# A change to a kernel

A Trainium2 kernel in raw Bass. Each change is traced through the code before it is run; then its result is given, and at the end why.

## The inputs

From the reference program:

~~~python
kernel_name = 'mk_xattn_ffn_d4_seqx_r4_8193b8'
~~~

The reference program's inputs, by name, type and shape:

~~~text
x: float32 [8, 512, 256]
ctx_1024: float32 [8, 512, 256]
L0_xattn_Wq: float32 [256, 256]
L0_xattn_bq: float32 [256]
L0_xattn_Wk: float32 [256, 256]
L0_xattn_bk: float32 [256]
L0_xattn_Wv: float32 [256, 256]
L0_xattn_bv: float32 [256]
L0_xattn_Wo: float32 [256, 256]
L0_xattn_bo: float32 [256]
L0_ffn_Wq: float32 [256, 256]
L0_ffn_bq: float32 [256]
L0_ffn_Wk: float32 [256, 256]
L0_ffn_bk: float32 [256]
L0_ffn_Wv: float32 [256, 256]
L0_ffn_bv: float32 [256]
L0_ffn_Wp: float32 [256, 256]
L0_ffn_bp: float32 [256]
L0_ffn_Wr: float32 [15, 256]
L0_ffn_br: float32 [15]
L0_ffn_Ws: float32 [2, 256]
L0_ffn_bs: float32 [2]
L0_ffn_temperature: float32 [16, 1, 1]
L0_ffn_query_embedding: float32 [16, 1, 16]
L1_xattn_wq: float32 [256, 256]
L1_xattn_bq: float32 [256]
L1_xattn_wk: float32 [256, 256]
L1_xattn_bk: float32 [256]
L1_xattn_wv: float32 [256, 256]
L1_xattn_bv: float32 [256]
L1_xattn_wo: float32 [256, 256]
L1_xattn_bo: float32 [256]
L1_ffn_w_fc: float32 [1024, 256]
L1_ffn_b_fc: float32 [1024]
L1_ffn_w_proj: float32 [256, 1024]
L1_ffn_b_proj: float32 [256]
L2_xattn_Wq: float32 [256, 256]
L2_xattn_bq: float32 [256]
L2_xattn_Wk: float32 [256, 256]
L2_xattn_bk: float32 [256]
L2_xattn_Wv: float32 [256, 256]
L2_xattn_bv: float32 [256]
L2_xattn_Wp: float32 [256, 256]
L2_xattn_bp: float32 [256]
L2_ffn_W1: float32 [1024, 256]
L2_ffn_b1: float32 [1024]
L2_ffn_W2: float32 [256, 1024]
L2_ffn_b2: float32 [256]
L3_xattn_Wq: float32 [256, 1024]
L3_xattn_Wk: float32 [256, 1024]
L3_xattn_Wv: float32 [256, 1024]
L3_xattn_Wk_ip: float32 [256, 1024]
L3_xattn_Wv_ip: float32 [256, 1024]
L3_xattn_Wk_ap: float32 [256, 1024]
L3_xattn_Wv_ap: float32 [256, 1024]
L3_xattn_Wo: float32 [1024, 256]
L3_xattn_bo: float32 [256]
L3_xattn_rel_k: float32 [33, 64]
L3_xattn_rel_v: float32 [33, 64]
L3_xattn_alpha: float32 []
L3_xattn_beta: float32 []
L3_ffn_Wg: float32 [8, 256, 256]
L3_ffn_Wu: float32 [8, 256, 256]
L3_ffn_Wd: float32 [8, 256, 256]
L3_ffn_Wr: float32 [256, 8]
L3_ffn_temperature: float32 [1]
~~~

## The kernel

This version passes the check below. Parts that the changes do not touch are left out, as marked.

~~~python
from contextlib import ExitStack
import concourse.bass as bass
from concourse import mybir
F32 = mybir.dt.float32
BF16 = mybir.dt.bfloat16
U32 = mybir.dt.uint32
ALU = mybir.AluOpType
ACT = mybir.ActivationFunctionType
AX = mybir.AxisListType
P = 128
SEQS = 8
S = 512
D = 256
TILES = S // P
C = D // P
# ... lines 16 to 33 left out
    def sb(self, name, shape, dt):
        return self.stack.enter_context(self.nc.sbuf_tensor(f"{self.name}_{name}", shape, dt))
    def ps(self, name, shape, dt):
        return self.stack.enter_context(self.nc.psum_tensor(f"{self.name}_{name}", shape, dt))
    def sem(self, name):
        self.sems.append(self.nc.alloc_semaphore(f"{self.name}_{name}"))
        return self.sems[-1]
# ... lines 41 to 44 left out
        self.number, self.parity, self.later = number, number % 2, number > 0
        self.there = 0 <= number < ITEMS
        self.layer, self.seq = number // SEQS, number % SEQS
        self.cross = self.layer != 1
        self.kind = "cross" if self.cross else "mixture"
# ... lines 50 to 56 left out
    def rows(self, x_sb, t, n):
        return x_sb[:, self.seq * TILES + t:self.seq * TILES + t + n, :]
STEPS = 32
def rounds(steps):
    for number in range(-2, ITEMS + 1):
# ... lines 62 to 74 left out
    if what in ("k", "xnT", "q", "qT"):
# ... lines 76 to 78 left out
    if what in ("hT", "gates", "y") or (what, c) == ("raw", 3):
# ... lines 80 to 85 left out
    x_sb, ident, identb, own_rows = G["x"], G["ident"], G["identb"], G["own"]
# ... lines 87 to 89 left out
        more = {"bq": [P, D], "qe": [P, C], "temp": [P, C], "wgate": [P, C, 17], "bgate": [P, TILES, 17]}
# ... lines 91 to 94 left out
        stats = ph.sb("stats", [P, TILES, 6], F32)
        wait_spot = ph.sb("wait_spot", [P, 1], F32)
        mv = ph.sb("mv", [P, TILES, 2], F32)
        vareps = ph.sb("vareps", [P, TILES], F32)
        rstd = ph.sb("rstd", [P, TILES], F32)
        xn = ph.sb("xn", [P, TILES, D], F32)
        xnT = ph.sb("xnT", [P, C, S], F32)
# ... lines 102 to 139 left out
        ps_t = ph.ps("ps_t", [P, S], F32)
        weights_in = {layer: ph.sem(f"{layer}_weights_in") for layer in LAYERS}
# ... lines 142 to 144 left out
        bn_done, stats_ready, vareps_ready, rstd_ready, xn_ready, biased = (
            ph.sem("bn_done"), ph.sem("stats_ready"), ph.sem("vareps_ready"), ph.sem("rstd_ready"),
            ph.sem("xn_ready"), ph.sem("biased"))
# ... lines 148 to 236 left out
                nc.gpsimd.tensor_tensor(vareps[:], mv[:, :, 1], G["eps"][:].broadcast_to([P, TILES]),
                                        ALU.add).then_inc(vareps_ready, 1)
                pool.wait_ge(vareps_ready, q.count(1, 1))
                nc.gpsimd.tensor_tensor(rstd[:], vareps[:], G["neghalf"][:].broadcast_to([P, TILES]),
                                        ALU.pow).then_inc(rstd_ready, 1)
# ... lines 242 to 261 left out
                nc.gpsimd.tensor_tensor(rnorm[:], qlen[:], G["neghalf"][:].broadcast_to([P, TILES * HEADS]),
                                        ALU.pow).then_inc(rnorm_ready, 1)
# ... lines 264 to 316 left out
            def moments(q):
                dve.wait_ge(bn_done, q.count(TILES, TILES))
                V.memset(wait_spot[:], 0.0)
                for t in range(TILES):
                    V.bn_aggr(mv[:, t, :], stats[:, t, :]).then_inc(stats_ready, 1)
            def normalised(q, tiles):
                if tiles[0] == 0:
                    dve.wait_ge(rstd_ready, q.count(1, 1))
                for t in tiles:
                    V.tensor_scalar(xn[:, t, :], q.rows(x_sb, t, 1).rearrange("p a d -> p (a d)"),
                                    mv[:, t, 0:1], rstd[:, t:t + 1], ALU.subtract, ALU.mult).then_inc(xn_ready, 1)
# ... lines 328 to 582 left out
            def turned(src, c):
                for t in range(TILES):
                    i = nc.tensor.transpose(ps_t[:, t * P:(t + 1) * P], src[:, t, c * P:(c + 1) * P], ident[:])
                return i
            def projected(w, c, moving):
                for ci in range(C):
                    i = nc.tensor.matmul(ps_t[:], w[:, ci, c * P:(c + 1) * P], moving[:, ci, :],
                                         start=(ci == 0), stop=(ci == C - 1))
                return i
# ... lines 592 to 677 left out
def build(nc, T, phases):
    with ExitStack() as st:
        G = {
            "x": st.enter_context(nc.sbuf_tensor("x_res", [P, SEQS * TILES, D], F32)),
            "ident": st.enter_context(nc.sbuf_tensor("ident", [P, P], F32)),
            "identb": st.enter_context(nc.sbuf_tensor("identb", [P, P], BF16)),
            "own": st.enter_context(nc.sbuf_tensor("own", [P, 4, P], F32)),
            "neghalf": st.enter_context(nc.sbuf_tensor("neghalf", [P, 1], F32)),
            "eps": st.enter_context(nc.sbuf_tensor("eps", [P, 1], F32)),
            "one": st.enter_context(nc.sbuf_tensor("one", [P, 1], F32)),
# ... lines 688 to 706 left out
        for f, name, kind in PHASES:
# ... lines 708 to 718 left out
    def __init__(self, ph, turned=F32, width=1):
        self.stats = ph.sb("stats", [P, TILES, 6], F32)
        self.wait_spot = ph.sb("wait_spot", [P, 1], F32)
        self.mv = ph.sb("mv", [P, TILES, 2], F32)
        self.vareps = ph.sb("vareps", [P, TILES], F32)
        self.rstd = ph.sb("rstd", [P, TILES], F32)
        self.xn = ph.sb("xn", [P, TILES, D], F32)
        self.bn_done, self.stats_ready = ph.sem("bn_done"), ph.sem("stats_ready")
        self.ve_ready, self.rstd_ready, self.xn_ready = ph.sem("ve_ready"), ph.sem("rstd_ready"), ph.sem("xn_ready")
    def moments(self, nc, dve, G, seq):
        x_sb = G["x"]
        for t in range(TILES):
            nc.vector.bn_stats(self.stats[:, t, :], x_sb[:, bass.ds(seq * TILES + t, 1), :]
                               .rearrange("p a d -> p (a d)")).then_inc(self.bn_done, 1)
        dve.wait_ge(self.bn_done, seq * TILES + TILES)
        nc.vector.memset(self.wait_spot[:], 0.0)
        for t in range(TILES):
            nc.vector.bn_aggr(self.mv[:, t, :], self.stats[:, t, :]).then_inc(self.stats_ready, 1)
    def normalised(self, nc, dve, G, seq):
        dve.wait_ge(self.rstd_ready, seq + 1)
        for t in range(TILES):
            i = nc.vector.tensor_scalar(self.xn[:, t, :], G["x"][:, bass.ds(seq * TILES + t, 1), :]
                                        .rearrange("p a d -> p (a d)"), self.mv[:, t, 0:1],
                                        self.rstd[:, t:t + 1], ALU.subtract, ALU.mult)
        i.then_inc(self.xn_ready, 1)
    def deviation(self, nc, pool, G, seq):
        pool.wait_ge(self.stats_ready, seq * TILES + TILES)
        nc.gpsimd.tensor_tensor(self.vareps[:], self.mv[:, :, 1], G["eps"][:].broadcast_to([P, TILES]),
                                ALU.add).then_inc(self.ve_ready, 1)
        pool.wait_ge(self.ve_ready, seq + 1)
        nc.gpsimd.tensor_tensor(self.rstd[:], self.vareps[:], G["neghalf"][:].broadcast_to([P, TILES]),
                                ALU.pow).then_inc(self.rstd_ready, 1)
def over_sequences(engine, body):
    with engine.Fori(0, SEQS - 1) as seq:
        body(seq, True)
    body(SEQS - 1, False)
# ... lines 755 to 758 left out
HID = 1024
def quantised_ffn(nc, T, G, name, kind):
    x_sb, ident, identb = G["x"], G["ident"], G["identb"]
    FB = HID // BLOCK
    KB = D // BLOCK
    KH = HID // P
    with Phase(nc, name) as ph:
        nm = Norm(ph)
# ... lines 767 to 791 left out
        ps_h = ph.ps("ps_h", [P, 2, HID], F32)
        ps_t = ph.ps("ps_t", [P, 2, KH, P], BF16)
        ps_y = ph.ps("ps_y", [P, 2, 512], F32)
        weights_in, w_step, w_quant = ph.sem("weights_in"), ph.sem("w_step"), ph.sem("w_quant")
# ... lines 796 to 798 left out
        h_ps, hg_ready, hmag_ready, hsum_ready = (ph.sem("h_ps"), ph.sem("hg_ready"), ph.sem("hmag_ready"),
                                                  ph.sem("hsum_ready"))
        h_step, hq_ready, hqT_ps, hqT_ready = (ph.sem("h_step"), ph.sem("hq_ready"), ph.sem("hqT_ps"),
                                               ph.sem("hqT_ready"))
        y_ps, x_done, biased = ph.sem("y_ps"), ph.sem("x_done"), ph.sem("biased")
        W = T[name]
# ... lines 805 to 815 left out
            def body(seq, more):
                pool.wait_ge(nm.xn_ready, seq + 1)
                xs = x_sb[:, bass.ds(seq * TILES, TILES), :]
                nc.gpsimd.tensor_tensor(xs, xs, bpr[:].unsqueeze(1).broadcast_to([P, TILES, D]),
                                        ALU.add).then_inc(biased, 1)
                for t in range(TILES):
                    pool.wait_ge(hmag_ready, seq * TILES + t + 1)
                    nc.gpsimd.tensor_tensor(blocks(hsum[:, t % 2]), blocks(hg[:, t % 2]),
                                            hmag[:, t % 2].unsqueeze(2).broadcast_to([P, FB, BLOCK]),
                                            ALU.add).then_inc(hsum_ready, 1)
                    if more and t == 0:
                        nm.deviation(nc, pool, G, seq + 1)
# ... lines 828 to 942 left out
            def turned(seq, t):
                act.wait_ge(hqT_ps, seq * TILES + t + 1)
                nc.scalar.copy(hqT[:, t % 2], ps_t[:, t % 2]).then_inc(hqT_ready, 1)
            def body(seq, more):
                gelu(seq, 2)
                turned(seq, 0)
                gelu(seq, 3)
                turned(seq, 1)
                turned(seq, 2)
                if more:
                    inputs_turned(seq + 1)
                turned(seq, 3)
                if more:
                    gelu(seq + 1, 0)
                    gelu(seq + 1, 1)
# ... lines 958 to 962 left out
        def _(pe):
# ... lines 964 to 985 left out
            def hidden(seq, t):
# ... lines 987 to 1011 left out
            def body(seq, more):
# ... lines 1013 to 1038 left out
def feature_attention(nc, T, G, name, kind):
    x_sb, ident = G["x"], G["ident"]
    H8 = P // HD
    with Phase(nc, name) as ph:
        nm = Norm(ph)
        wq = ph.sb("wq", [P, C, D], F32)
# ... lines 1045 to 1051 left out
        xnT = ph.sb("xnT", [P, C, S], F32)
# ... lines 1053 to 1065 left out
        weights_in, kv_free, kv_here = ph.sem("weights_in"), ph.sem("kv_free"), ph.sem("kv_here")
        xnT_ps, xnT_ready, kv_ps, q_ps = ph.sem("xnT_ps"), ph.sem("xnT_ready"), ph.sem("kv_ps"), ph.sem("q_ps")
# ... lines 1068 to 1071 left out
        hT_ps, hT_ready, y_ps, x_done, biased = (ph.sem("hT_ps"), ph.sem("hT_ready"), ph.sem("y_ps"),
                                                 ph.sem("x_done"), ph.sem("biased"))
        set_up = ph.sem("set_up")
        W = T[name]
# ... lines 1076 to 1087 left out
        def _(pool):
# ... lines 1089 to 1092 left out
            def body(seq, more):
                if more:
                    nm.deviation(nc, pool, G, seq + 1)
                pool.wait_ge(nm.xn_ready, seq + 1)
                xs = x_sb[:, bass.ds(seq * TILES, TILES), :]
                nc.gpsimd.tensor_tensor(xs, xs, bo[:].unsqueeze(1).broadcast_to([P, TILES, D]),
                                        ALU.add).then_inc(biased, 1)
            over_sequences(pool, body)
        @block.vector
        def _(dve):
# ... lines 1103 to 1167 left out
            def body(seq, more):
# ... lines 1169 to 1178 left out
                dve.wait_ge(y_ps, seq + 1)
                dve.wait_ge(biased, seq + 1)
                xs = x_sb[:, bass.ds(seq * TILES, TILES), :]
                nc.vector.tensor_tensor(xs, xs, ps_b[:].rearrange("p a (b d) -> p (a b) d", b=2),
                                        ALU.add).then_inc(x_done, 1)
                if more:
                    queries_divided(seq + 1)
            dve.sem_inc(x_done, 1)
# ... lines 1187 to 1191 left out
            dve.wait_ge(x_done, SEQS + 1)
        @block.scalar
        def _(act):
            def turned(seq):
                act.wait_ge(xnT_ps, seq + 1)
                nc.scalar.copy(xnT[:], ps_c[:]).then_inc(xnT_ready, 1)
# ... lines 1198 to 1203 left out
            def body(seq, more):
                act.wait_ge(qT_ps, seq + 1)
                nc.scalar.copy(qT[:], ps_b[:]).then_inc(qT_ready, 1)
                if more:
                    key_exponentials(seq + 1)
                    turned(seq + 1)
                act.wait_ge(hT_ps, seq + 1)
                nc.scalar.copy(hT[:], ps_c[:]).then_inc(hT_ready, 1)
                if more:
                    query_exponentials(seq + 1)
# ... lines 1214 to 1218 left out
        def _(pe):
            pe.wait_ge(weights_in, 16 * NW)
# ... lines 1221 to 1227 left out
            def turn(seq):
                pe.wait_ge(nm.xn_ready, seq + 1)
                for c in range(C):
                    for t in range(TILES):
                        i = nc.tensor.transpose(ps_c[:, c, t * P:(t + 1) * P], nm.xn[:, t, c * P:(c + 1) * P],
                                                ident[:])
                i.then_inc(xnT_ps, 1)
            def queries(seq):
                pe.wait_ge(xnT_ready, seq + 1)
# ... lines 1237 to 1242 left out
            def body(seq, more):
# ... lines 1244 to 1252 left out
                pe.wait_ge(x_done, seq + 1)
# ... lines 1254 to 1273 left out
                for c in range(C):
                    for t in range(TILES):
                        i = nc.tensor.transpose(ps_c[:, c, t * P:(t + 1) * P], htok[:, t, c * P:(c + 1) * P],
                                                ident[:])
# ... lines 1278 to 1284 left out
                                             hT[:, c, t * P:(t + 1) * P], wo[:, c, :],
                                             start=(c == 0), stop=(c == C - 1))
                i.then_inc(y_ps, 1)
            turn(0)
            keys_values(0)
            pe.wait_ge(kv_ps, 1)
            pe.sem_inc(kv_free, 1)
            queries(0)
            over_sequences(pe, body)
MAGIC = 1.5 * 2.0 ** 23
# ... lines 1295 to 1455 stand in the diff
GOLDEN_LOWER = 0.5 - 0.28768207245178085
GOLDEN_UPPER = 0.5
def routed_ffn(nc, T, G, name, kind):
    x_sb, ident = G["x"], G["ident"]
    E = EXPERTS
    with Phase(nc, name) as ph:
        nm = Norm(ph)
        wg = ph.sb("wg", [P, C, E * EI], F32)
        wu = ph.sb("wu", [P, C, E * EI], F32)
# ... lines 1465 to 1470 left out
        xnT = ph.sb("xnT", [P, C, S], F32)
# ... lines 1472 to 1478 left out
        ps_y = ph.ps("ps_y", [P, 2, 512], F32)
        ps_x = ph.ps("ps_x", [P, 2, 512], F32)
        weights_in, set_up = ph.sem("weights_in"), ph.sem("set_up")
        xnT_ps, xnT_ready, r_ps, r_step, r_exp1, r_exp2 = (ph.sem("xnT_ps"), ph.sem("xnT_ready"), ph.sem("r_ps"),
                                                           ph.sem("r_step"), ph.sem("r_exp1"), ph.sem("r_exp2"))
        gu_ps, act_ready, h_ready, y_ps, y_taken = (ph.sem("gu_ps"), ph.sem("act_ready"), ph.sem("h_ready"),
                                                    ph.sem("y_ps"), ph.sem("y_taken"))
        r_exp1s, weights_ready = ph.sem("r_last"), ph.sem("weights_ready")
        experts_in = [ph.sem("first_experts_in"), ph.sem("last_experts_in")]
        W = T[name]
# ... lines 1489 to 1491 left out
        def _(sp):
            for dst, key in ((wr, "wr"), (temp, "temp"), (earlier, "earlier")):
                sp.dma_start(dst[:], W[key]).then_inc(weights_in, 16)
            for half in range(2):
                cols, chunks = slice(half * E * EI // 2, (half + 1) * E * EI // 2), slice(half * E, (half + 1) * E)
                sp.dma_start(wg[:, :, cols], W["wg"][:, :, cols]).then_inc(experts_in[half], 16)
                sp.dma_start(wu[:, :, cols], W["wu"][:, :, cols]).then_inc(experts_in[half], 16)
                sp.dma_start(wd[:, chunks], W["wd"][:, chunks]).then_inc(experts_in[half], 16)
        @block.gpsimd
        def _(pool):
            def body(seq, more):
                if more:
                    nm.deviation(nc, pool, G, seq + 1)
# ... lines 1505 to 1507 left out
        def _(dve):
            nm.moments(nc, dve, G, 0)
            nm.normalised(nc, dve, G, 0)
            dve.wait_ge(weights_in, 16 * NW)
            nc.vector.reciprocal(rtemp[:], temp[:]).then_inc(set_up, 1)
# ... lines 1513 to 1515 left out
            def routing(seq):
# ... lines 1517 to 1559 left out
                V.tensor_reduce(one["osum"][:], r["out"][:], AX.X, ALU.add).then_inc(r_exp1s, 1)
# ... lines 1561 to 1563 left out
                V.reciprocal(one["ro"][:], one["osum"][:]).then_inc(r_exp1s, 1)
                dve.wait_ge(r_exp1s, seq * 4 + 4)
            def routed(seq):
                dve.wait_ge(r_exp1s, seq * 4 + 4)
                V.tensor_tensor(r["weights"][:], r["out"][:], one["ro"][:].unsqueeze(2)
                                .broadcast_to([P, TILES, E]), ALU.mult).then_inc(weights_ready, 1)
            def gated(seq, e, hc):
                n = 2 * e + hc
                dve.wait_ge(act_ready, seq * 2 * E + n + 1)
                V.tensor_tensor(h[:, e % 2, hc], act_g[:, n % 2], ps_gu[:, n % 2, 1], ALU.mult
                                ).then_inc(h_ready, 1)
            def summed(seq, e, tiles):
                for t in tiles:
                    n = TILES * e + t
                    dve.wait_ge(y_ps, seq * E * TILES + n + 1)
                    if e >= 1:
                        dve.wait_ge(y_taken, seq * E * TILES + n - TILES + 1)
                    xt = x_sb[:, bass.ds(seq * TILES + t, 1), :].rearrange("p a d -> p (a d)")
                    V.scalar_tensor_tensor(out=xt, in0=ps_y[:, n % 2, 0:D], scalar=r["weights"][:, t, e:e + 1],
                                           in1=xt, op0=ALU.mult, op1=ALU.add).then_inc(y_taken, 1)
            def body(seq, more):
# ... lines 1585 to 1605 left out
        def _(act):
            act.wait_ge(set_up, 2)
            def turned(seq):
                act.wait_ge(xnT_ps, seq + 1)
                nc.scalar.copy(xnT[:], ps_x[:]).then_inc(xnT_ready, 1)
# ... lines 1611 to 1622 left out
            def body(seq, more):
                for n in range(2, 2 * E):
                    silu(seq, n)
                if more:
                    turned(seq + 1)
                    router_exponentials(seq + 1)
                    for n in range(2):
                        act.wait_ge(h_ready, seq * 2 * E + 2 * E + n - 1)
                        silu(seq + 1, n)
# ... lines 1632 to 1637 left out
        def _(pe):
            pe.wait_ge(weights_in, 16 * NW)
            def turn(seq):
                pe.wait_ge(nm.xn_ready, seq + 1)
                for c in range(C):
                    for t in range(TILES):
                        i = nc.tensor.transpose(ps_x[:, c, t * P:(t + 1) * P], nm.xn[:, t, c * P:(c + 1) * P],
                                                ident[:])
                i.then_inc(xnT_ps, 1)
# ... lines 1647 to 1672 left out
            def body(seq, more):
# ... lines 1674 to 1701 left out
def streams_weights(nc, stack):
    shapes = {"wq": [P, C, 1024], **{f"w{a}{s}": [P, C, 1024] for a in "kv" for s in range(3)}, "wo": [P, 8, D]}
    return {k: stack.enter_context(nc.sbuf_tensor(f"streams_{k}", shape, F32)) for k, shape in shapes.items()}
class Seq:
# ... lines 1706 to 1713 left out
    def rows(self, x_sb, t, n):
        return x_sb[:, bass.ds(self.count(TILES, t), n), :]
# ... lines 1716 to 1725 left out
    for what, c in FILLS[p]:
# ... lines 1727 to 1753 left out
    for seq in range(SEQS):
# ... lines 1755 to 1757 left out
def streams_attention(nc, T, G, name, kind):
    x_sb, ident = G["x"], G["ident"]
    SCALE = DIMH ** -0.5
    with Phase(nc, name) as ph:
        nm = Norm(ph)
        ahead = G["streams"]
        wq, wo = ahead["wq"], ahead["wo"]
# ... lines 1765 to 1774 left out
        xnT = ph.sb("xnT", [P, C, S], F32)
# ... lines 1776 to 1792 left out
        ps = ph.ps("ps", [P, 8, 512], F32)
        SB, TB, OB, PJ = 0, 4, 6, 7
        weights_in, rel_zeroed, tanh_done, set_up = (ph.sem("weights_in"), ph.sem("rel_zeroed"), ph.sem("tanh_done"),
                                                     ph.sem("set_up"))
        kv_here, kvm_zeroed, kvm_ready = ph.sem("kv_here"), ph.sem("kvm_zeroed"), ph.sem("kvm_ready")
        in_bank = {w: ph.sem(f"{w}_ps") for w in (*FILL_PER, "X")}
        taken = {w: ph.sem(f"{w}_taken") for w in (*FILL_PER, "X")}
# ... lines 1800 to 1806 left out
        rs_ready, biased = ph.sem("rs_ready"), ph.sem("biased")
        W = T[name]
# ... lines 1809 to 1879 left out
        def _(dve):
# ... lines 1881 to 1932 left out
            def evict(q, g, what, c, first):
# ... lines 1934 to 1951 left out
                elif what == "Y":
# ... lines 1953 to 1956 left out
                    xs = mine.rows(x_sb, 2 * c, 2)
# ... lines 1958 to 1984 left out
        def _(act):
# ... lines 1986 to 1988 left out
            def evict(q, g, what, c, first):
# ... lines 1990 to 1995 left out
                elif what == "V":
                    if not (first and gd < 2):
                        act.wait_ge(pv_done, q.count(LAST, PAIRS * (gd - 1)))
                    if c == 0:
                        nc.scalar.activation(v[gd % 2][:, 0], ps[:, PJ, 0:GH * DIMH], ACT.Identity, scale=fac[:, 0:1])
                        i = nc.scalar.activation(v[gd % 2][:, 1], ps[:, PJ, GH * DIMH:], ACT.Identity,
                                                 scale=fac[:, 1:2])
# ... lines 2003 to 2010 left out
            def exps(q, n, first):
# ... lines 2012 to 2014 left out
                for e in range(2):
                    for s, (a, b) in enumerate(SEGMENTS):
                        i = nc.scalar.activation(pexp[:, n % 4, e, a:b], ps[:, SB + 2 * (n % 2) + e, a:b], ACT.Exp,
                                                 bias=nmax[:, n % 4, s, e:e + 1], accum_out=sums[:, n % 4, s, e:e + 1])
                i.then_inc(exp_done, 1)
            def turned(q, m, e, first):
                act.wait_ge(pt_ps, q.count(2 * LAST, 2 * m + e + 1))
                if e == 0 and not (first and m < 2):
                    act.wait_ge(pv_done, q.count(LAST, m - 1))
                nc.scalar.copy(pT[:, m % 2, e], ps[:, TB + e]).then_inc(pt_ready, 1)
# ... lines 2025 to 2051 left out
        def _(pe):
# ... lines 2053 to 2055 left out
            def fill(q, g, p, slot, what, c, first, last):
# ... lines 2057 to 2066 left out
                elif what == "Q":
                    pe.wait_ge(taken["X"], mine.count(2, 2))
# ... lines 2069 to 2124 left out
            def turn(q, m, e, first):
                pe.wait_ge(p_ready, q.count(2 * LAST, 2 * m + e + 1))
                if not (first and m == 0):
                    pe.wait_ge(pt_ready, q.count(2 * LAST, 2 * m + e - 1))
                for kt in range(TILES):
                    i = nc.tensor.transpose(ps[:, TB + e, kt * P:(kt + 1) * P], pexp[:, m % 4, e, kt * P:(kt + 1) * P],
                                            ident[:])
                i.then_inc(pt_ps, 1)
# ... lines 2133 to 2151 left out
            def steps(q, g, first, last):
                for p in range(PAIRS):
# ... lines 2154 to 2157 left out
                    for k, (w, c) in enumerate(due):
                        if k == 0:
                            fill(q, g, p, k, w, c, first, last)
                    if g >= 0 and there(n - 2, first, last):
                        turn(q, n - 2, 0, first)
                        turn(q, n - 2, 1, first)
                    if g >= 0 and there(n - 3, first, last):
                        values(q, n - 3, first)
                    for k, (w, c) in enumerate(due):
# ... lines 2167 to 2169 left out
def more_arrays(A, arrays, chunked, columns, rows):
# ... lines 2171 to 2176 left out
    arrays["L1f.bpr"] = rows(A["L1_ffn_b_proj"])
    arrays["L2x.wq"] = chunked(A["L2_xattn_Wq"].T)
    arrays["L2x.wkv"] = chunked(np.concatenate([A["L2_xattn_Wk"].T, A["L2_xattn_Wv"].T], 1))
    arrays["L2x.wo"] = chunked(A["L2_xattn_Wp"].T)
    arrays["L2x.bqk"] = np.stack([rows(A["L2_xattn_bq"]), rows(A["L2_xattn_bk"])], 1)
    arrays["L2x.bv"] = rows(A["L2_xattn_bv"])
    arrays["L2x.bo"] = rows(A["L2_xattn_bp"])
    eye8 = np.eye(8, dtype=np.float32)
    arrays["L2x.mask"] = np.concatenate([np.kron(eye8, np.ones((16, 16), np.float32)),
                                         np.kron(eye8, np.ones((16, 1), np.float32))], 1)
# ... lines 2187 to 2193 stand in the diff
        arrays[f"L3x.wv{s}"] = chunked(A["L3_xattn_Wv" + end])
    arrays["L3x.wo"] = chunked(A["L3_xattn_Wo"])
    arrays["L3x.bo"] = rows(A["L3_xattn_bo"])
    relk = np.zeros((128, 2 * REL + 1), np.float32)
    relk[0:DIMH, 0:REL] = relk[DIMH:, REL:2 * REL] = A["L3_xattn_rel_k"].T
    relk[:, 2 * REL] = np.tile(A["L3_xattn_rel_k"][0], 2)
    arrays["L3x.relk"] = relk
    relv = np.zeros((128, 128), np.float32)
    relv[0:REL, 0:DIMH] = relv[DIMH:DIMH + REL, DIMH:2 * DIMH] = A["L3_xattn_rel_v"]
    arrays["L3x.relv"] = relv
# ... lines 2204 to 2206 left out
    arrays["L3x.gains"] = rows(np.stack([A["L3_xattn_alpha"], A["L3_xattn_beta"]]))
    masks = np.zeros((128, 3), np.float32)
    for s, (a, b) in enumerate(SEGMENTS):
# ... lines 2210 to 2215 left out
    arrays["L3f.temp"] = rows(A["L3_ffn_temperature"])
    arrays["L3f.earlier"] = rows(np.tril(np.ones((8, 8), np.float32), -1))
def more_scratch(nc, T):
    T["rel_scratch"] = nc.dram_tensor("rel_scratch", (P, GH, SKEW), F32, kind="Internal").ap()
    T["prob_scratch"] = nc.dram_tensor("prob_scratch", (P, GH, SKEW), F32, kind="Internal").ap()
PHASES = [
# ... lines 2222 to 2224 left out
    (ternary_ffn, "L2f", ""),
# ... lines 2226 to 2229 left out
def kernel(**inputs):
# ... lines 2231 to 2233 left out
    A = {k: np.asarray(v) for k, v in inputs.items()}
    def chunked(w):
        return np.ascontiguousarray(w.reshape(w.shape[0] // 128, 128, w.shape[1]).transpose(1, 0, 2))
    def columns(b):
        return np.ascontiguousarray(b.reshape(-1, 128).T)
    def rows(b):
        return np.ascontiguousarray(np.broadcast_to(b, (128,) + b.shape))
    arrays = {"x": A["x"], "ctxT": np.ascontiguousarray(
        A["ctx_1024"].transpose(0, 2, 1).reshape(8, 2, 128, 512).transpose(0, 2, 1, 3)),
        "ident": np.eye(128, dtype=np.float32)}
# ... lines 2244 to 2262 left out
    arrays = {k: np.ascontiguousarray(v) for k, v in arrays.items()
              if "." not in k or k.split(".")[0] in ALL_PHASES}
    nc = _bacc.Bacc("TRN2", target_bir_lowering=False, num_devices=1)
    T = {}
# ... lines 2267 to 2272 left out
    T["parts_scratch"] = nc.dram_tensor("parts_scratch", (2, 3, 2, 128, 512), BF16, kind="Internal").ap()
    more_scratch(nc, T)
    T["out"] = nc.dram_tensor("out_x", (8, 512, 256), F32, kind="ExternalOutput").ap()
# ... lines 2276 to 2278 left out
~~~

## The check

Each version is built for the chip and then run in the instruction-level simulator with its race detector on. The run must end, and the outputs must be finite and agree with the reference within bounds. A version can fail by a data race, a semaphore race, a deadlock, NaN or inf, wrong values, a read of memory that it has not written, or a refusal by the build. The simulator fills memory that was never written with NaN and refuses most reads of bytes that still belong to an earlier tile. The race detector takes semaphore waits and drains, with what follows from them, as order. Queue order serves between TensorE's matmuls and transposes, except in the row-tile case below; on another engine it does not order a compute instruction's write after an earlier compute instruction's read, whatever the distance. It also counts as data races, when nothing orders them, two engines on one PSUM bank and 32-partition quadrant, reads included; two matmuls from different row tiles of one tiling mode into one bank and quadrant; and two Pool instructions in which different Q7 cores both read or both write the same 16 partitions, the cores being counted from each operand's start partition. A wait on an engine's compute instruction covers its earlier compute instructions. Most reads of SBUF or PSUM bytes last written under another tensor's name are refused, padding included.

## Change 1, to the kernel above

~~~diff
--- before.py
+++ after.py
@@ -1295,161 +1295,285 @@
 def ternary_ffn(nc, T, G, name, kind):
     x_sb, ident = G["x"], G["ident"]
     KH = HID // P
+    STEPS_F = SEQS * KH
+    AHEAD = 3
     with Phase(nc, name) as ph:
-        nm = Norm(ph)
+        stats = ph.sb("stats", [P, TILES, 6], F32)
+        mv = ph.sb("mv", [P, TILES, 2], F32)
+        wait_spot = ph.sb("wait_spot", [P, 1], F32)
+        negone = ph.sb("negone", [P, 1], F32)
+        vareps = ph.sb("vareps", [P, TILES], F32)
+        negmean = ph.sb("negmean", [P, TILES], F32)
+        rstd = ph.sb("rstd", [P, TILES], F32)
+        shift = ph.sb("shift", [P, TILES], F32)
+        xn = ph.sb("xn", [P, TILES, D], F32)
         w1 = ph.sb("w1", [P, C, HID], F32)
         w2 = ph.sb("w2", [P, KH, D], F32)
         b1 = ph.sb("b1", [P, KH], F32)
-        b2 = ph.sb("b2", [P, D], F32)
+        b2 = ph.sb("b2", [P, C], F32)
         ones = ph.sb("ones", [P, P], F32)
         rowsum = ph.sb("rowsum", [P, 2], F32)
         gamma = ph.sb("gamma", [P, 2], F32)
         rgamma = ph.sb("rgamma", [P, 2], F32)
-        xnT = ph.sb("xnT", [P, C, S], F32)
-        xparts = ph.sb("xparts", [P, 3, C, S], BF16)
         w1q = ph.sb("w1q", [P, C, HID], BF16)
         w2q = ph.sb("w2q", [P, KH, D], BF16)
-        hf = ph.sb("hf", [P, 4, S], F32)
-        hparts = ph.sb("hparts", [P, 3, KH, S], BF16)
-        ps_x = ph.ps("ps_x", [P, 2, 512], F32)
-        ps_h = ph.ps("ps_h", [P, 4, 512], F32)
-        ps_y = ph.ps("ps_y", [P, 2, 512], F32)
-        weights_in, w_step, sum_ps, w_quant = (ph.sem("weights_in"), ph.sem("w_step"), ph.sem("sum_ps"),
-                                               ph.sem("w_quant"))
-        xnT_ps, xnT_ready, h_ps, h_ready, y_ps = (ph.sem("xnT_ps"), ph.sem("xnT_ready"), ph.sem("h_ps"),
-                                                  ph.sem("h_ready"), ph.sem("y_ps"))
-        x_done, biased, x_step, x_split = ph.sem("x_done"), ph.sem("biased"), ph.sem("x_step"), ph.sem("x_split")
-        high_ready, rest_ready, mid_ready = ph.sem("high_ready"), ph.sem("rest_ready"), ph.sem("mid_ready")
+        xrest = ph.sb("xrest", [P, C, S], F32)
+        xparts = ph.sb("xparts", [P, 2, 3, C, S], BF16)
+        hf = ph.sb("hf", [P, 3, S], F32)
+        hrest = ph.sb("hrest", [P, 2, S], F32)
+        hparts = ph.sb("hparts", [P, 4, 3, S], BF16)
+        yT = ph.sb("yT", [P, C, S], F32)
+        ps_h = ph.ps("ps_h", [P, 3, 512], F32)
+        ps_yT = ph.ps("ps_yT", [P, C, 512], F32)
+        ps_t = ph.ps("ps_t", [P, 3, 512], F32)
+        w1_in, w2_in, b1_in, b2_in = ph.sem("w1_in"), ph.sem("w2_in"), ph.sem("b1_in"), ph.sem("b2_in")
+        w_step, sum_ps, w_quant = ph.sem("w_step"), ph.sem("sum_ps"), ph.sem("w_quant")
+        bn_done, stats_ready, pool_step, rstd_ready, xn_ready = (
+            ph.sem("bn_done"), ph.sem("stats_ready"), ph.sem("pool_step"), ph.sem("rstd_ready"), ph.sem("xn_ready"))
+        turn_ps, x_high, x_rest, x_mid, x_low = (ph.sem("turn_ps"), ph.sem("x_high"), ph.sem("x_rest"),
+                                                 ph.sem("x_mid"), ph.sem("x_low"))
+        h_ps, h_high, h_rest, h_mid, h_low = (ph.sem("h_ps"), ph.sem("h_high"), ph.sem("h_rest"), ph.sem("h_mid"),
+                                              ph.sem("h_low"))
+        h_used, yT_ready, x_done = ph.sem("h_used"), ph.sem("yT_ready"), ph.sem("x_done")
         W = T[name]
         block = ph.stack.enter_context(nc.Block())
+        order = [("x", 0), ("x", 1)]
+        for seq in range(SEQS):
+            order += [("x", C * (seq + 1) + c) for c in range(C)] * (seq < SEQS - 1)
+            order += [("y", 2 * seq + pair) for pair in range(2)]
+        number = {what: n for n, what in enumerate(order)}
         @block.sync
         def _(sp):
-            for dst, key in ((w1, "w1"), (w2, "w2"), (b1, "b1"), (b2, "b2")):
-                sp.dma_start(dst[:], W[key]).then_inc(weights_in, 16)
+            for dst, key, there in ((w1, "w1", w1_in), (b1, "b1", b1_in), (w2, "w2", w2_in), (b2, "b2", b2_in)):
+                sp.dma_start(dst[:], W[key]).then_inc(there, 16)
             for key, dst in G["streams"].items():
                 sp.dma_start(dst[:], T["L3x"][key]).then_inc(G["streams_in"], 16)
         @block.gpsimd
         def _(pool):
-            pool.wait_ge(weights_in, 64)
-            nm.deviation(nc, pool, G, 0)
-            def body(seq, more):
-                if more:
-                    nm.deviation(nc, pool, G, seq + 1)
-                for f in range(KH):
-                    pool.wait_ge(high_ready, seq * KH + f + 1)
-                    nc.gpsimd.tensor_tensor(hf[:, f % 4], hf[:, f % 4], hparts[:, 0, f],
-                                            ALU.subtract).then_inc(rest_ready, 1)
-                pool.wait_ge(nm.xn_ready, seq + 1)
-                xs = x_sb[:, bass.ds(seq * TILES, TILES), :]
-                nc.gpsimd.tensor_tensor(xs, xs, b2[:].unsqueeze(1).broadcast_to([P, TILES, D]),
-                                        ALU.add).then_inc(biased, 1)
-            over_sequences(pool, body)
+            nc.gpsimd.memset(negone[:], -1.0).then_inc(pool_step, 1)
+            pool.wait_ge(pool_step, 1)
+            for seq in range(SEQS):
+                pool.wait_ge(stats_ready, seq * TILES + TILES)
+                nc.gpsimd.tensor_tensor(negmean[:], mv[:, :, 0], negone[:].broadcast_to([P, TILES]),
+                                        ALU.mult).then_inc(pool_step, 1)
+                nc.gpsimd.tensor_tensor(vareps[:], mv[:, :, 1], G["eps"][:].broadcast_to([P, TILES]),
+                                        ALU.add).then_inc(pool_step, 1)
+                pool.wait_ge(pool_step, 3 * seq + 3)
+                if seq:
+                    pool.wait_ge(xn_ready, seq)
+                nc.gpsimd.tensor_tensor(rstd[:], vareps[:], G["neghalf"][:].broadcast_to([P, TILES]),
+                                        ALU.pow).then_inc(pool_step, 1)
+                pool.wait_ge(pool_step, 3 * seq + 4)
+                nc.gpsimd.tensor_tensor(shift[:], negmean[:], rstd[:], ALU.mult).then_inc(rstd_ready, 1)
         @block.vector
         def _(dve):
-            nc.vector.memset(ones[:], 1.0).then_inc(w_step, 1)
-            nm.moments(nc, dve, G, 0)
-            nm.normalised(nc, dve, G, 0)
-            dve.wait_ge(weights_in, 64)
-            for k, w in enumerate((w1, w2)):
-                nc.vector.tensor_reduce(rowsum[:, k:k + 1], w[:].rearrange("p a b -> p (a b)"), AX.X, ALU.add,
-                                        apply_absolute_value=True).then_inc(w_step, 1)
-            dve.wait_ge(sum_ps, 1)
-            nc.vector.tensor_scalar(gamma[:], ps_x[:, 0, 0:2], 1.0 / (D * HID), 1e-5, ALU.mult,
-                                    ALU.add).then_inc(w_step, 1)
-            dve.wait_ge(w_step, 4)
-            nc.vector.reciprocal(rgamma[:], gamma[:]).then_inc(w_step, 1)
-            dve.wait_ge(w_step, 5)
-            for k, (w, wq) in enumerate(((w1, w1q), (w2, w2q))):
-                nc.vector.tensor_scalar(w[:], w[:], rgamma[:, k:k + 1], MAGIC, ALU.mult, ALU.add).then_inc(w_step, 1)
-                dve.wait_ge(w_step, 6 + 2 * k)
-                nc.vector.tensor_scalar(w[:], w[:], -MAGIC, 1.0, ALU.add, ALU.min).then_inc(w_step, 1)
-                dve.wait_ge(w_step, 7 + 2 * k)
-                nc.vector.tensor_scalar(wq[:], w[:], -1.0, None, ALU.max).then_inc(w_quant, 1)
-            def tokens_split(seq):
-                dve.wait_ge(xnT_ready, seq + 1)
-                nc.vector.tensor_copy(xparts[:, 0], xnT[:]).then_inc(x_step, 1)
-                dve.wait_ge(x_step, seq * 3 + 1)
-                nc.vector.tensor_tensor(xnT[:], xnT[:], xparts[:, 0], ALU.subtract).then_inc(x_step, 1)
-                dve.wait_ge(x_step, seq * 3 + 2)
-                nc.vector.tensor_copy(xparts[:, 1], xnT[:]).then_inc(x_step, 1)
-                dve.wait_ge(x_step, seq * 3 + 3)
-                nc.vector.tensor_tensor(xparts[:, 2], xnT[:], xparts[:, 1], ALU.subtract).then_inc(x_split, 1)
-            def body(seq, more):
-                if more:
-                    dve.wait_ge(h_ps, seq * KH + 1)
-                    nm.moments(nc, dve, G, seq + 1)
-                for f in range(KH):
-                    dve.wait_ge(rest_ready, seq * KH + f + 1)
-                    nc.vector.tensor_copy(hparts[:, 1, f], hf[:, f % 4]).then_inc(mid_ready, 1)
-                    dve.wait_ge(mid_ready, seq * KH + f + 1)
-                    nc.vector.tensor_tensor(hparts[:, 2, f], hf[:, f % 4], hparts[:, 1, f],
-                                            ALU.subtract).then_inc(h_ready, 1)
-                    if more and f == 1:
-                        nm.normalised(nc, dve, G, seq + 1)
-                if more:
-                    tokens_split(seq + 1)
-                dve.wait_ge(y_ps, seq + 1)
-                dve.wait_ge(biased, seq + 1)
-                xs = x_sb[:, bass.ds(seq * TILES, TILES), :]
-                nc.vector.tensor_tensor(xs, xs, ps_y[:].rearrange("p a (b d) -> p (a b) d", b=2),
-                                        ALU.add).then_inc(x_done, 1)
-            tokens_split(0)
-            over_sequences(dve, body)
-            dve.wait_ge(x_done, SEQS)
+            V = nc.vector
+            def moments(seq):
+                for t in range(TILES):
+                    V.bn_stats(stats[:, t, :], x_sb[:, seq * TILES + t, :]).then_inc(bn_done, 1)
+                dve.wait_ge(bn_done, seq * TILES + TILES)
+                V.memset(wait_spot[:], 0.0)
+                if seq:
+                    dve.wait_ge(rstd_ready, seq)
+                for t in range(TILES):
+                    V.bn_aggr(mv[:, t, :], stats[:, t, :]).then_inc(stats_ready, 1)
+            def tokens_rest(m):
+                seq, c = m // C, m % C
+                dve.wait_ge(x_high, m + 1)
+                V.tensor_tensor(xrest[:, c], ps_t[:, number[("x", m)] % 3], xparts[:, seq % 2, 0, c],
+                                ALU.subtract).then_inc(x_rest, 1)
+            def tokens_low(m):
+                seq, c = m // C, m % C
+                dve.wait_ge(x_mid, m + 1)
+                V.tensor_tensor(xparts[:, seq % 2, 2, c], xrest[:, c], xparts[:, seq % 2, 1, c],
+                                ALU.subtract).then_inc(x_low, 1)
+            def magnitude(k, w, there):
+                dve.wait_ge(there, 16)
+                V.tensor_reduce(rowsum[:, k:k + 1], w[:].rearrange("p a b -> p (a b)"), AX.X, ALU.add,
+                                apply_absolute_value=True).then_inc(w_step, 1)
+            def ternary(k, w, wq):
+                dve.wait_ge(sum_ps, k + 1)
+                V.tensor_scalar(gamma[:, k:k + 1], ps_t[:, 2, k:k + 1], 1.0 / (D * HID), 1e-5, ALU.mult,
+                                ALU.add).then_inc(w_step, 1)
+                dve.wait_ge(w_step, 5 * k + 3)
+                V.reciprocal(rgamma[:, k:k + 1], gamma[:, k:k + 1]).then_inc(w_step, 1)
+                dve.wait_ge(w_step, 5 * k + 4)
+                V.tensor_scalar(w[:], w[:], rgamma[:, k:k + 1], MAGIC, ALU.mult, ALU.add).then_inc(w_step, 1)
+                dve.wait_ge(w_step, 5 * k + 5)
+                V.tensor_scalar(w[:], w[:], -MAGIC, 1.0, ALU.add, ALU.min).then_inc(w_step, 1)
+                dve.wait_ge(w_step, 5 * k + 6)
+                V.tensor_scalar(wq[:], w[:], -1.0, None, ALU.max).then_inc(w_quant, 1)
+            def hidden_split(g):
+                slot = g % 4
+                dve.wait_ge(h_high, 2 * g + 2)
+                if g >= 2:
+                    dve.wait_ge(h_low, g - 1)
+                V.tensor_tensor(hrest[:, g % 2], hf[:, g % 3], hparts[:, slot, 0], ALU.subtract).then_inc(h_rest, 1)
+                dve.wait_ge(h_rest, g + 1)
+                V.tensor_copy(hparts[:, slot, 1], hrest[:, g % 2]).then_inc(h_mid, 1)
+                dve.wait_ge(h_mid, g + 1)
+                V.tensor_tensor(hparts[:, slot, 2], hrest[:, g % 2], hparts[:, slot, 1], ALU.subtract).then_inc(h_low, 1)
+            def summed(m):
+                dve.wait_ge(turn_ps, number[("y", m)] + 1)
+                xs = x_sb[:, 2 * m:2 * m + 2, :].rearrange("p a d -> p (a d)")
+                V.tensor_tensor(xs, xs, ps_t[:, number[("y", m)] % 3], ALU.add).then_inc(x_done, 1)
+            V.memset(ones[:], 1.0).then_inc(w_step, 1)
+            moments(0)
+            tokens_rest(0)
+            tokens_rest(1)
+            magnitude(0, w1, w1_in)
+            tokens_low(0)
+            tokens_low(1)
+            ternary(0, w1, w1q)
+            moments(1)
+            magnitude(1, w2, w2_in)
+            ternary(1, w2, w2q)
+            for g in range(STEPS_F):
+                seq, f = g // KH, g % KH
+                hidden_split(g)
+                if f == 1 and seq < SEQS - 1:
+                    tokens_rest(C * seq + C)
+                    tokens_rest(C * seq + C + 1)
+                if f == 2 and seq:
+                    summed(2 * seq - 2)
+                    summed(2 * seq - 1)
+                if f == 3 and seq < SEQS - 1:
+                    tokens_low(C * seq + C)
+                    tokens_low(C * seq + C + 1)
+                if f == 4 and seq < SEQS - 2:
+                    moments(seq + 2)
+            summed(2 * SEQS - 2)
+            summed(2 * SEQS - 1)
+            dve.wait_ge(x_done, 2 * SEQS)
         @block.scalar
         def _(act):
-            act.wait_ge(weights_in, 64)
-            def turned(seq):
-                act.wait_ge(xnT_ps, seq + 1)
-                nc.scalar.copy(xnT[:], ps_x[:]).then_inc(xnT_ready, 1)
-            def body(seq, more):
-                for f in range(KH):
-                    act.wait_ge(h_ps, seq * KH + f + 1)
-                    if f >= 4:
-                        act.wait_ge(h_ready, seq * KH + f - 3)
-                    nc.scalar.activation(hf[:, f % 4], ps_h[:, f % 4], ACT.Relu, bias=b1[:, f:f + 1])
-                    nc.scalar.activation(hparts[:, 0, f], ps_h[:, f % 4], ACT.Relu,
-                                         bias=b1[:, f:f + 1]).then_inc(high_ready, 1)
-                if more:
-                    turned(seq + 1)
-            turned(0)
-            over_sequences(act, body)
+            def normalised(seq):
+                act.wait_ge(rstd_ready, seq + 1)
+                if seq:
+                    act.wait_ge(turn_ps, number[("x", C * seq - 1)] + 1)
+                for t in range(TILES):
+                    i = nc.scalar.activation(xn[:, t, :], x_sb[:, seq * TILES + t, :], ACT.Identity,
+                                             bias=shift[:, t:t + 1], scale=rstd[:, t:t + 1])
+                i.then_inc(xn_ready, 1)
+            def tokens_high(m):
+                seq, c = m // C, m % C
+                act.wait_ge(turn_ps, number[("x", m)] + 1)
+                if seq >= 2:
+                    act.wait_ge(h_ps, KH * (seq - 1))
+                nc.scalar.copy(xparts[:, seq % 2, 0, c], ps_t[:, number[("x", m)] % 3]).then_inc(x_high, 1)
+            def tokens_mid(m):
+                seq, c = m // C, m % C
+                act.wait_ge(x_rest, m + 1)
+                nc.scalar.copy(xparts[:, seq % 2, 1, c], xrest[:, c]).then_inc(x_mid, 1)
+            def rectified(g):
+                f = g % KH
+                act.wait_ge(h_ps, g + 1)
+                if g >= 3:
+                    act.wait_ge(h_rest, g - 2)
+                if g >= 4:
+                    act.wait_ge(h_used, g - 3)
+                nc.scalar.activation(hf[:, g % 3], ps_h[:, g % 3], ACT.Relu, bias=b1[:, f:f + 1]).then_inc(h_high, 1)
+                nc.scalar.activation(hparts[:, g % 4, 0], ps_h[:, g % 3], ACT.Relu,
+                                     bias=b1[:, f:f + 1]).then_inc(h_high, 1)
+            def output(seq):
+                act.wait_ge(h_used, KH * seq + KH)
+                if seq:
+                    act.wait_ge(turn_ps, number[("y", 2 * seq - 1)] + 1)
+                for c in range(C):
+                    nc.scalar.activation(yT[:, c], ps_yT[:, c], ACT.Identity, bias=b2[:, c:c + 1]).then_inc(yT_ready, 1)
+            normalised(0)
+            tokens_high(0)
+            tokens_high(1)
+            tokens_mid(0)
+            tokens_mid(1)
+            normalised(1)
+            act.wait_ge(b1_in, 16)
+            act.wait_ge(b2_in, 16)
+            for g in range(STEPS_F):
+                seq, f = g // KH, g % KH
+                rectified(g)
+                if f == 2 and seq:
+                    output(seq - 1)
+                if f == 3 and seq < SEQS - 1:
+                    tokens_high(C * seq + C)
+                    tokens_high(C * seq + C + 1)
+                if f == 5 and seq < SEQS - 1:
+                    tokens_mid(C * seq + C)
+                    tokens_mid(C * seq + C + 1)
+                if f == 7 and seq < SEQS - 2:
+                    normalised(seq + 2)
+            output(SEQS - 1)
         @block.tensor
         def _(pe):
-            pe.wait_ge(w_step, 3)
-            nc.tensor.matmul(ps_x[:, 0, 0:2], ones[:], rowsum[:], start=True, stop=True).then_inc(sum_ps, 1)
+            def freed(what):
+                n = number[what]
+                if n < 3:
+                    return
+                kind, m = order[n - 3]
+                pe.wait_ge(x_rest if kind == "x" else x_done, m + 1)
+            def tokens_turned(m):
+                seq, c = m // C, m % C
+                pe.wait_ge(xn_ready, seq + 1)
+                freed(("x", m))
+                for t in range(TILES):
+                    i = nc.tensor.transpose(ps_t[:, number[("x", m)] % 3, t * P:(t + 1) * P],
+                                            xn[:, t, c * P:(c + 1) * P], ident[:])
+                i.then_inc(turn_ps, 1)
+            def output_turned(m):
+                seq = m // 2
+                pe.wait_ge(yT_ready, C * seq + C)
+                freed(("y", m))
+                for j in range(2):
+                    t = 2 * (m % 2) + j
+                    for c in range(C):
+                        i = nc.tensor.transpose(ps_t[:, number[("y", m)] % 3, j * D + c * P:j * D + c * P + P],
+                                                yT[:, c, t * P:(t + 1) * P], ident[:])
+                i.then_inc(turn_ps, 1)
+            def hidden(g):
+                seq, f = g // KH, g % KH
+                if f == 0:
+                    pe.wait_ge(x_low, C * seq + C)
+                if g >= 3:
+                    pe.wait_ge(h_high, 2 * g - 4)
+                for ci in range(C):
+                    for part in range(3):
+                        i = nc.tensor.matmul(ps_h[:, g % 3, :], w1q[:, ci, f * P:(f + 1) * P],
+                                             xparts[:, seq % 2, part, ci, :], start=(ci == 0 and part == 0),
+                                             stop=(ci == C - 1 and part == 2))
+                i.then_inc(h_ps, 1)
+            def projected(g):
+                seq, f = g // KH, g % KH
+                if f == 0 and seq:
+                    pe.wait_ge(yT_ready, C * seq)
+                pe.wait_ge(h_low, g + 1)
+                for c in range(C):
+                    for part in range(3):
+                        i = nc.tensor.matmul(ps_yT[:, c, :], w2q[:, f, c * P:(c + 1) * P], hparts[:, g % 4, part, :],
+                                             start=(f == 0 and part == 0), stop=(f == KH - 1 and part == 2))
+                i.then_inc(h_used, 1)
+            tokens_turned(0)
+            tokens_turned(1)
+            pe.wait_ge(w_step, 2)
+            nc.tensor.matmul(ps_t[:, 2, 0:1], ones[:], rowsum[:, 0:1], start=True, stop=True).then_inc(sum_ps, 1)
+            pe.wait_ge(w_quant, 1)
+            for g in range(AHEAD):
+                hidden(g)
+            pe.wait_ge(w_step, 7)
+            nc.tensor.matmul(ps_t[:, 2, 1:2], ones[:], rowsum[:, 1:2], start=True, stop=True).then_inc(sum_ps, 1)
             pe.wait_ge(w_quant, 2)
-            def turn(seq):
-                pe.wait_ge(nm.xn_ready, seq + 1)
-                for c in range(C):
-                    for t in range(TILES):
-                        i = nc.tensor.transpose(ps_x[:, c, t * P:(t + 1) * P], nm.xn[:, t, c * P:(c + 1) * P],
-                                                ident[:])
-                i.then_inc(xnT_ps, 1)
-            def body(seq, more):
-                pe.wait_ge(x_split, seq + 1)
-                for f in range(KH):
-                    if f >= 4:
-                        pe.wait_ge(high_ready, seq * KH + f - 3)
-                    for ci in range(C):
-                        for part in range(3):
-                            i = nc.tensor.matmul(ps_h[:, f % 4, :], w1q[:, ci, f * P:(f + 1) * P],
-                                                 xparts[:, part, ci, :], start=(ci == 0 and part == 0),
-                                                 stop=(ci == C - 1 and part == 2))
-                    i.then_inc(h_ps, 1)
-                if more:
-                    turn(seq + 1)
-                for t in range(TILES):
-                    for f in range(KH):
-                        if t == 0:
-                            pe.wait_ge(h_ready, seq * KH + f + 1)
-                        for part in range(3):
-                            i = nc.tensor.matmul(ps_y[:, t // 2, (t % 2) * D:(t % 2) * D + D],
-                                                 hparts[:, part, f, t * P:(t + 1) * P], w2q[:, f, :],
-                                                 start=(f == 0 and part == 0), stop=(f == KH - 1 and part == 2))
-                i.then_inc(y_ps, 1)
-            turn(0)
-            over_sequences(pe, body)
+            for g in range(STEPS_F):
+                seq, f = g // KH, g % KH
+                if g + AHEAD < STEPS_F:
+                    hidden(g + AHEAD)
+                if f == 0 and seq < SEQS - 1:
+                    tokens_turned(C * seq + C)
+                    tokens_turned(C * seq + C + 1)
+                projected(g)
+                if f == 1 and seq:
+                    output_turned(2 * seq - 2)
+                    output_turned(2 * seq - 1)
+            output_turned(2 * SEQS - 2)
+            output_turned(2 * SEQS - 1)
 EXPERTS = 8
 EI = D
 GOLDEN_CENTER = 0.36787944117144233
@@ -2187,7 +2311,7 @@
     arrays["L2f.w1"] = chunked(A["L2_ffn_W1"].T)
     arrays["L2f.w2"] = chunked(A["L2_ffn_W2"].T)
     arrays["L2f.b1"] = columns(A["L2_ffn_b1"])
-    arrays["L2f.b2"] = rows(A["L2_ffn_b2"])
+    arrays["L2f.b2"] = columns(A["L2_ffn_b2"])
     arrays["L3x.wq"] = chunked(A["L3_xattn_Wq"])
     for s, end in enumerate(("", "_ip", "_ap")):
         arrays[f"L3x.wk{s}"] = chunked(A["L3_xattn_Wk" + end])
~~~

### Trace

1. The hunks, in order.
 - `ternary_ffn` declarations: `Norm` gives way to own `stats`, `mv`, `negmean`, `shift`, `xn`. `xparts` gains a parity index, `hparts` becomes 4 slots, `hf` 3, `hrest` 2. PSUM is now `ps_h` 3, `ps_yT` 2, `ps_t` 3 banks. Semaphores are renewed, with one per weight load.
 - `order`/`number`: a numbering of turns through `ps_t` slots modulo 3.
 - sync: loads in the order w1, b1, w2, b2, each with its own semaphore.
 - gpsimd: `negmean`, `vareps`, `rstd`, `shift`; the `b2` add is gone.
 - vector: unrolled splits, `summed`, weight quantising.
 - scalar: normalising, high and mid parts, ReLU, the transposed output with `b2`.
 - tensor: turns, `hidden` three steps ahead, `projected` into `ps_yT`, output turns.
 - host: `L2f.b2` by `columns`, giving [128, 2].

2. Space and operands. PSUM is 3 + 2 + 3 = 8 banks of 512 fp32, exactly the eight banks per partition. `columns(b2)` is (2,128).T = [128, 2], matching `b2` [P, C]. Pool reads only SBUF. The transposes take fp32 `xn` and `yT` with fp32 `ident`. The SBUF total cannot be formed from the printed lines.

3. Weights. `w_step` counts: `ones` 1, first magnitude 2, then 3, 4, 5, 6 in `ternary(0)`, second magnitude 7, then 8 to 11. The waits `5 * k + 3` give 3 and 8, and PE's `w_step, 2` and `w_step, 7` match. Is `ps_t` bank 2 safe for the second sum? `w_step` 7 follows the first gamma read on DVE. x2 also uses slot 2, but PE issues it after `w_quant, 2`, hence after the second gamma read. Closed.

4. Statistics. `mv` is rewritten only after `rstd_ready, seq`, and `rstd_ready` rises after the Pool reads of `mv`. Pool counts: memset 1, then 2, 3 and 4 for seq 0, and the waits `3 * seq + 3` and `+ 4` give 3 and 4. `rstd` and `shift` are rewritten after `xn_ready, seq`. Could `stats` be rewritten by `moments(1)` under the earlier `bn_aggr` reads? DVE has first passed `tokens_rest(0)`, whose `x_high` follows the turns, `xn_ready`, `rstd_ready` and all four `stats_ready` increments. Ordered.

5. Hidden slots. `ps_h[g % 3]`: PE waits `h_high, 2 * g - 4`, which is both ReLUs of g-3. `hf`: ACT waits `h_rest, g - 2`, the subtraction of g-3. `hparts`: `h_used, g - 3` is the projection of g-4. `hrest`: `h_low, g - 1` covers g-2. All four match their depths.

6. First sequence of the loop. PE at g = 0 issues `hidden(3)`, then x2 and x3. `freed(("x", 3))` looks at `order[0]` = x0 and waits `x_rest, 1`, met in the prologue. `turn_ps` becomes 4. DVE after `hidden_split(1)` waits `x_high` 3, then 4; ACT supplies them after `rectified(3)`, which needs `h_ps` 4 and `h_rest` 1, both available. ACT's mid parts come after `rectified(5)`, needing `h_used` 2 and `h_rest` 3; DVE has supplied `h_rest` 3 before it waits `x_mid` at g = 3. Sequence 0 moves on.

7. The turn numbering. The list is built as x0, x1; seq 0 adds x2, x3, y0, y1; seq 1 adds x4, x5, y2, y3. So x2=2, x3=3, y0=4, y1=5, x4=6, x5=7, y2=8. Does PE issue in that order? At g = 8 (seq 1, f = 0) it runs
 `tokens_turned(C * seq + C)` and the next, which are x4 and x5. Only at g = 9 does `if f == 1 and seq:` run `output_turned(2 * seq - 2)`, which is y0. PE's order is therefore x0, x1, x2, x3, x4, x5, y0, y1, and the list has y0, y1 before x4, x5. Numbers and issue order disagree from the fifth turn on. It remains to see what that does.

8. PE at g = 8. `hidden(11)` needs `h_high` 18, from `rectified(8)`: available. x4 waits `xn_ready` 3, from `normalised(2)` at ACT's g = 7. `freed(("x", 4))` has n = 6, `order[3]` = x3, so `x_rest, 4`: met on DVE at g = 1. x4 is turned and `turn_ps` is 5. Next, x5: n = 7, `order[4]` = y0, so
 `pe.wait_ge(x_rest if kind == "x" else x_done, m + 1)`
 becomes `x_done >= 1`.

9. Who raises `x_done` to 1? Only `summed(0)` on DVE, run at g = 10 (`if f == 2 and seq`). Before it, at g = 9, DVE runs `tokens_rest(4)` (C*1 + 2 = 4), which waits `x_high >= 5`. That comes from ACT's `tokens_high(4)` at g = 11, which waits `turn_ps, number[("x", 4)] + 1` = 7. `turn_ps` stands at 5, and the sixth and seventh increments are x5 and y0, both behind PE's present wait. So PE waits for DVE, DVE for ACT, ACT for PE.

10. Could another path break the ring? ACT may even stop earlier: `output(0)` after `rectified(10)` needs `h_used` 8, which PE gave at g = 7, so that passes. `rectified(11)` needs `h_ps` 12, issued before x4, `h_rest` 9, and `h_used` 8: these pass too. DVE before g = 9 needs `hidden_split(9)`, `h_high` 20, from `rectified(9)`, which has `h_used` 6. It then stops at `tokens_rest(4)`. Even without that wait, `summed(0)` could read nothing right, since y0 is turned only after x5. No schedule raises `x_done`; each queue is issued in program order and holds at its wait.

11. Is a fault met before that point? Up to g = 8 the `ps_t` slots in use are x0 slot 0, x1 slot 1, x2 slot 2, x3 slot 0, x4 slot 0. x3 waits for x0's `x_rest`, and x4 for x3's. `tokens_rest` follows `tokens_high` through `x_high`, so ACT and DVE do not share a bank at once. `xparts` parity 0 for x4 is guarded by `h_ps` 8. No earlier race appears.

12. Weighing. The mismatched turn order is certain on every schedule and stops the kernel in this phase's second sequence, before any output could be compared. The forecast is a deadlock, with PE holding on `x_done` for x5, DVE on `x_high` 5 and ACT on `turn_ps` 7.

Verdict before the run: it deadlocks (chance of passing: 2 in 100).

### Result

The version deadlocked.

~~~text
DeadlockException: Deadlock detected!
simulate(): machine quiescent with 17 timeline(s) still parked — deadlock:
  Core 0: ACT waits for PE, PE waits for DVE, DVE waits for ACT.
  The program has branches, so an instruction said to be still to come may never run.
  Core 0: ACT is stuck at I-20943 (EventSemaphore, just before kernel.py:1463): L2f_turn_ps (Sem118) is 5 and must be >= 7. PE I-21499 (Matmult, kernel.py:1519) would add 1, but comes 3 instructions after I-21496, where PE is stuck; 26 more instructions would add
~~~

## Trying a fix

Step 7 found the fault. PE I-21496 is x5's `x_done` hold; ACT's `L2f_turn_ps` is 5, below `number[("x", 4)] + 1` = 7; the message is cut after "would add". The repair must supply a list matching PE's issue order: each y pair one sequence later.

~~~diff
--- before.py
+++ after.py
@@ -1341,5 +1341,6 @@
         for seq in range(SEQS):
             order += [("x", C * (seq + 1) + c) for c in range(C)] * (seq < SEQS - 1)
-            order += [("y", 2 * seq + pair) for pair in range(2)]
+            order += [("y", 2 * seq - 2 + pair) for pair in range(2)] * (seq > 0)
+        order += [("y", 2 * SEQS - 2 + pair) for pair in range(2)]
         number = {what: n for n, what in enumerate(order)}
         @block.sync
~~~

The list keeps 32 turns and becomes x0 to x3, x4, x5, y0, y1, x6, x7, y2, y3, as PE issues them. Then x5 waits `x_rest` 3, and y1 waits `x_rest` 5, which needs only x4's `turn_ps` 5. In steady state x7 waits y0's `x_done`, already reached. Slots, `freed` and all `turn_ps` waits follow the same list. The risk is a race or numerical error that the deadlock hid; none is found in the printed code. Chance of passing: 90 in 100.

The patched version passed the check.

The run confirms that all 32 turns complete and the outputs agree; the patched version was not run on a chip. The patch cures the fault: list and PE issue order now match. It gives up no part of the change, and no other printed place needs mending. The forecast's "needs only x4's `turn_ps` 5" is too narrow: `tokens_high(4)` also waits for `h_ps` 8, and `rectified(11)` comes before it on ACT.

## Why change 1 failed

The rule comes from the code: `number` must list the turns in the order in which PE issues them, since it fixes both the `ps_t` slot and the count waited for. Before the change `ps_x` and `ps_y` were separate, so no such list existed. The ring is of real semaphore waits, and the Trainium skill's page on debugging hangs names unsatisfiable waits as a cause, so a chip would hang (not run).

The trace in hindsight. The forecast was right. Steps 7 to 9 decided it, and they hold. The message confirms the three-engine ring and ACT's place in it; the waits of DVE and PE on `x_high` and `x_done` are from the code, since the printed part of the message does not name them. Step 2 left the SBUF total open on left-out lines; that this version built and ran settles that it fits. Step 11 looked for races only up to the deadlock; the patched version's pass shows that the check found none after it either.

To carry over. When a Python list numbers uses of rotating slots, write out the order in which the issuing engine really makes them, over the boundary between two sequences, and compare it with the list; then follow each wait derived from a number to the instruction that raises it.
